# Ordering the first layer norm's statistics on the Activation engine after the start-up fills of the shared work area

A Trainium2 kernel in raw Bass, reviewed for correctness before it was run.

## The reference

~~~python
import numpy as np
import jax
import jax.numpy as jnp
def _softmax(x, axis=-1):
    return jax.nn.softmax(x, axis=axis)
def _gelu(x):
    return jax.nn.gelu(x, approximate=True)
def _silu(x):
    return jax.nn.silu(x)
def _sigmoid(x):
    return jax.nn.sigmoid(x)
def _layernorm(x, axis=-1, eps=1e-05):
    m = jnp.mean(x, axis=axis, keepdims=True)
    v = jnp.var(x, axis=axis, keepdims=True)
    return (x - m) / jnp.sqrt(v + eps)
def _scatter_add(tgt, idx, src, axis=0):
    return tgt.at[idx].add(src)
def _segment_sum(src, seg, n):
    return jax.ops.segment_sum(src, seg, n)
kernel_name = 'mk_gnn_preln_d4_gnn_r8_732382'
def setup_inputs(seed: int=0):
    np.random.seed(seed)
    _w = jnp.asarray
    def _rec_inputs():
        import jax
        import jax.numpy as jnp
        _gk = jax.random.key(seed)
        x = -0.000202 + 1 * jax.random.normal(jax.random.fold_in(_gk, 1), (6250, 128), jnp.float32)
        _s = jax.random.randint(jax.random.fold_in(_gk, 2), (100000,), 0, 6250, jnp.int32)
        _d = jax.random.randint(jax.random.fold_in(_gk, 3), (100000,), 0, 6250, jnp.int32)
        _loop = jnp.arange(6250, dtype=jnp.int32)
        src = jnp.concatenate([_s, _d, _loop])
        dst = jnp.concatenate([_d, _s, _loop])
        _o = jnp.argsort(dst, stable=True)
        src = src[_o]
        dst = dst[_o]
        edge_attr_64 = 0.000189758 + 1.00013 * jax.random.normal(jax.random.fold_in(_gk, 11), (206250, 64), jnp.float32)
        edge_weight = jax.random.uniform(jax.random.fold_in(_gk, 13), (206250,), jnp.float32, 0.0, 0.999998)
        return (x, src, dst, edge_attr_64, edge_weight)
    x, src, dst, edge_attr_64, edge_weight = _rec_inputs()
    def _L0_gnn_setup():
        import jax, jax.numpy as jnp
        import numpy as np
        N, E, D, H = (6250, 100000, 128, 4)
        DH = D // H
        BN_EPS = 1e-05
        key = jax.random.key(seed)
        ks = jax.random.split(key, 16)
        s = 0.02
        inp = {'x': jax.random.normal(ks[0], (N, D), dtype=jnp.float32), 'edge_index': jax.random.randint(ks[1], (2, E), 0, N, dtype=jnp.int64), 'Wk': jax.random.normal(ks[2], (D, D), dtype=jnp.float32) * s, 'bk': jnp.zeros((D,), jnp.float32), 'Wm': jax.random.normal(ks[3], (D, D), dtype=jnp.float32) * s, 'bm': jnp.zeros((D,), jnp.float32), 'Wq': jax.random.normal(ks[4], (D, D), dtype=jnp.float32) * s, 'bq': jnp.zeros((D,), jnp.float32), 'W1': jax.random.normal(ks[5], (D, D), dtype=jnp.float32) * s, 'b1': jnp.zeros((D,), jnp.float32), 'gamma': jnp.ones((D,), jnp.float32), 'beta': jnp.zeros((D,), jnp.float32), 'W2': jax.random.normal(ks[6], (D, D), dtype=jnp.float32) * s, 'b2': jnp.zeros((D,), jnp.float32)}
        return inp
    _L0_gnn_all = _L0_gnn_setup()
    _L0_gnn_in = {k: v for k, v in _L0_gnn_all.items() if k in ('Wk', 'bk', 'Wm', 'bm', 'Wq', 'bq', 'W1', 'b1', 'gamma', 'beta', 'W2', 'b2')}
    del _L0_gnn_all
    def _L1_gnn_setup():
        import jax, jax.numpy as jnp
        import numpy as np
        N_NODES = 6250
        N_EDGES = 100000
        IN_F = 128
        OUT_F = 128
        HEADS = 8
        HEAD_DIM = OUT_F // HEADS
        EDGE_F = 64
        key = jax.random.key(seed)
        ks = jax.random.split(key, 12)
        s = 0.05
        return {'node_features': jax.random.normal(ks[0], (N_NODES, IN_F), jnp.float32), 'edge_index': jax.random.randint(ks[1], (2, N_EDGES), 0, N_NODES, jnp.int32), 'edge_features': jax.random.normal(ks[2], (N_EDGES, EDGE_F), jnp.float32), 'Wq': jax.random.normal(ks[3], (IN_F, OUT_F), jnp.float32) * s, 'bq': jnp.zeros((OUT_F,), jnp.float32), 'Wk': jax.random.normal(ks[4], (IN_F, OUT_F), jnp.float32) * s, 'bk': jnp.zeros((OUT_F,), jnp.float32), 'Wv': jax.random.normal(ks[5], (IN_F, OUT_F), jnp.float32) * s, 'bv': jnp.zeros((OUT_F,), jnp.float32), 'We': jax.random.normal(ks[6], (EDGE_F, HEADS), jnp.float32) * s, 'be': jnp.zeros((HEADS,), jnp.float32), 'Wo': jax.random.normal(ks[7], (OUT_F, OUT_F), jnp.float32) * s, 'bo': jnp.zeros((OUT_F,), jnp.float32)}
    _L1_gnn_all = _L1_gnn_setup()
    _L1_gnn_in = {k: v for k, v in _L1_gnn_all.items() if k in ('Wq', 'bq', 'Wk', 'bk', 'Wv', 'bv', 'We', 'be', 'Wo', 'bo')}
    del _L1_gnn_all
    def _L2_gnn_setup():
        import jax, jax.numpy as jnp
        import numpy as np
        N_NODES = 6250
        N_EDGES = 100000
        IN_F = 128
        OUT_F = 32
        HEADS = 4
        NEG_SLOPE = 0.2
        EPS = 1e-10
        def _xavier(key, shape):
            fan_in, fan_out = (shape[-2], shape[-1])
            bound = float(np.sqrt(6.0 / (fan_in + fan_out)))
            return jax.random.uniform(key, shape, jnp.float32, -bound, bound)
        key = jax.random.key(seed)
        kx, ke, kw, ks, kd = jax.random.split(key, 5)
        x = jax.random.normal(kx, (N_NODES, IN_F), jnp.float32)
        edge_index = jax.random.randint(ke, (2, N_EDGES), 0, N_NODES, jnp.int32)
        W = _xavier(kw, (HEADS, IN_F, OUT_F))
        a_src = _xavier(ks, (HEADS, OUT_F, 1))
        a_dst = _xavier(kd, (HEADS, OUT_F, 1))
        return {'x': x, 'edge_index': edge_index, 'W': W, 'a_src': a_src, 'a_dst': a_dst}
    _L2_gnn_all = _L2_gnn_setup()
    _L2_gnn_in = {k: v for k, v in _L2_gnn_all.items() if k in ('W', 'a_src', 'a_dst')}
    del _L2_gnn_all
    def _L3_gnn_setup():
        import jax, jax.numpy as jnp
        import numpy as np
        N = 12500
        D = 128
        E = 75000
        key = jax.random.key(seed)
        k = jax.random.split(key, 7)
        x = jax.random.normal(k[0], (N, D), dtype=jnp.float32)
        edge_index = jax.random.randint(k[1], (2, E), 0, N, dtype=jnp.int32)
        edge_weight = jax.random.uniform(k[2], (E,), dtype=jnp.float32)
        s = 1.0 / np.sqrt(D)
        W1 = jax.random.uniform(k[3], (D, D), minval=-s, maxval=s, dtype=jnp.float32)
        b1 = jax.random.uniform(k[4], (D,), minval=-s, maxval=s, dtype=jnp.float32)
        W2 = jax.random.uniform(k[5], (D, D), minval=-s, maxval=s, dtype=jnp.float32)
        b2 = jax.random.uniform(k[6], (D,), minval=-s, maxval=s, dtype=jnp.float32)
        return {'x': x, 'edge_index': edge_index, 'edge_weight': edge_weight, 'W1': W1, 'b1': b1, 'W2': W2, 'b2': b2}
    _L3_gnn_all = _L3_gnn_setup()
    _L3_gnn_in = {k: v for k, v in _L3_gnn_all.items() if k in ('W1', 'b1', 'W2', 'b2')}
    del _L3_gnn_all
    return {'x': x, 'src': src, 'dst': dst, 'edge_attr_64': edge_attr_64, 'edge_weight': edge_weight, 'L0_gnn_Wk': _L0_gnn_in['Wk'], 'L0_gnn_bk': _L0_gnn_in['bk'], 'L0_gnn_Wm': _L0_gnn_in['Wm'], 'L0_gnn_bm': _L0_gnn_in['bm'], 'L0_gnn_Wq': _L0_gnn_in['Wq'], 'L0_gnn_bq': _L0_gnn_in['bq'], 'L0_gnn_W1': _L0_gnn_in['W1'], 'L0_gnn_b1': _L0_gnn_in['b1'], 'L0_gnn_gamma': _L0_gnn_in['gamma'], 'L0_gnn_beta': _L0_gnn_in['beta'], 'L0_gnn_W2': _L0_gnn_in['W2'], 'L0_gnn_b2': _L0_gnn_in['b2'], 'L1_gnn_Wq': _L1_gnn_in['Wq'], 'L1_gnn_bq': _L1_gnn_in['bq'], 'L1_gnn_Wk': _L1_gnn_in['Wk'], 'L1_gnn_bk': _L1_gnn_in['bk'], 'L1_gnn_Wv': _L1_gnn_in['Wv'], 'L1_gnn_bv': _L1_gnn_in['bv'], 'L1_gnn_We': _L1_gnn_in['We'], 'L1_gnn_be': _L1_gnn_in['be'], 'L1_gnn_Wo': _L1_gnn_in['Wo'], 'L1_gnn_bo': _L1_gnn_in['bo'], 'L2_gnn_W': _L2_gnn_in['W'], 'L2_gnn_a_src': _L2_gnn_in['a_src'], 'L2_gnn_a_dst': _L2_gnn_in['a_dst'], 'L3_gnn_W1': _L3_gnn_in['W1'], 'L3_gnn_b1': _L3_gnn_in['b1'], 'L3_gnn_W2': _L3_gnn_in['W2'], 'L3_gnn_b2': _L3_gnn_in['b2']}
def reference(x, src, dst, edge_attr_64, edge_weight, L0_gnn_Wk, L0_gnn_bk, L0_gnn_Wm, L0_gnn_bm, L0_gnn_Wq, L0_gnn_bq, L0_gnn_W1, L0_gnn_b1, L0_gnn_gamma, L0_gnn_beta, L0_gnn_W2, L0_gnn_b2, L1_gnn_Wq, L1_gnn_bq, L1_gnn_Wk, L1_gnn_bk, L1_gnn_Wv, L1_gnn_bv, L1_gnn_We, L1_gnn_be, L1_gnn_Wo, L1_gnn_bo, L2_gnn_W, L2_gnn_a_src, L2_gnn_a_dst, L3_gnn_W1, L3_gnn_b1, L3_gnn_W2, L3_gnn_b2):
    import jax
    import jax.numpy as jnp
    def _L0_gnn_ref(x, edge_index, Wk, bk, Wm, bm, Wq, bq, W1, b1, gamma, beta, W2, b2):
        import jax, jax.numpy as jnp
        import numpy as np
        N, E, D, H = (6250, 100000, 128, 4)
        DH = D // H
        BN_EPS = 1e-05
        src = edge_index[0]
        dst = edge_index[1]
        x_i = x[dst]
        x_j = x[src]
        key = (x_i @ Wk + bk).reshape(-1, H, DH)
        msg = (x_j @ Wm + bm).reshape(-1, H, DH)
        query = (x_j @ Wq + bq).reshape(-1, H, DH) / jnp.sqrt(jnp.float32(DH))
        scores = jnp.sum(query * key, axis=2)
        smax = jax.ops.segment_max(scores, src, num_segments=N)
        e = jnp.exp(scores - smax[src])
        ssum = jax.ops.segment_sum(e, src, num_segments=N)
        alpha = e / ssum[src]
        cnt = jax.ops.segment_sum(jnp.ones((scores.shape[0],), jnp.float32), src, num_segments=N)
        alpha = alpha * cnt[src][:, None]
        out_e = (msg * alpha[:, :, None]).reshape(-1, D)
        out = jax.ops.segment_sum(out_e, dst, num_segments=N)
        h = out @ W1 + b1
        mean = jnp.mean(h, axis=0)
        var = jnp.var(h, axis=0)
        h = (h - mean) * jax.lax.rsqrt(var + BN_EPS) * gamma + beta
        h = jax.nn.relu(h)
        return h @ W2 + b2
    def _L1_gnn_ref(node_features, edge_index, edge_features, Wq, bq, Wk, bk, Wv, bv, We, be, Wo, bo):
        import jax, jax.numpy as jnp
        import numpy as np
        N_NODES = 6250
        N_EDGES = 100000
        IN_F = 128
        OUT_F = 128
        HEADS = 8
        HEAD_DIM = OUT_F // HEADS
        EDGE_F = 64
        n_nodes = node_features.shape[0]
        scale = HEAD_DIM ** (-0.5)
        sources = edge_index[0]
        targets = edge_index[1]
        q = (node_features @ Wq + bq).reshape(n_nodes, HEADS, HEAD_DIM)
        k = (node_features @ Wk + bk).reshape(n_nodes, HEADS, HEAD_DIM)
        v = (node_features @ Wv + bv).reshape(n_nodes, HEADS, HEAD_DIM)
        q_t = q[targets]
        k_s = k[sources]
        v_s = v[sources]
        scores = jnp.sum(q_t * k_s, axis=-1) * scale + (edge_features @ We + be)
        max_s = jax.ops.segment_max(scores, targets, num_segments=n_nodes)
        e = jnp.exp(scores - max_s[targets])
        denom = jax.ops.segment_sum(e, targets, num_segments=n_nodes) + 1e-10
        probs = e / denom[targets]
        weighted = (probs[:, :, None] * v_s).reshape(scores.shape[0], -1)
        agg = jax.ops.segment_sum(weighted, targets, num_segments=n_nodes)
        return agg @ Wo + bo
    def _L2_gnn_ref(x, edge_index, W, a_src, a_dst):
        import jax, jax.numpy as jnp
        import numpy as np
        N_NODES = 6250
        N_EDGES = 100000
        IN_F = 128
        OUT_F = 32
        HEADS = 4
        NEG_SLOPE = 0.2
        EPS = 1e-10
        def _xavier(key, shape):
            fan_in, fan_out = (shape[-2], shape[-1])
            bound = float(np.sqrt(6.0 / (fan_in + fan_out)))
            return jax.random.uniform(key, shape, jnp.float32, -bound, bound)
        num_nodes = x.shape[0]
        h = jnp.einsum('ni,hio->nho', x, W)
        src, dst = (edge_index[0], edge_index[1])
        e_src = jnp.einsum('nho,ho->nh', h, a_src[..., 0])
        e_dst = jnp.einsum('nho,ho->nh', h, a_dst[..., 0])
        e = e_src[src] + e_dst[dst]
        e = jnp.where(e >= 0, e, NEG_SLOPE * e)
        seg_max = jax.ops.segment_max(e, dst, num_segments=num_nodes)
        e_max = jnp.maximum(seg_max, 0.0)
        exp_e = jnp.exp(e - e_max[dst])
        sum_exp = jax.ops.segment_sum(exp_e, dst, num_segments=num_nodes)
        alpha = exp_e / (sum_exp[dst] + EPS)
        weighted = alpha[..., None] * h[src]
        out = jax.ops.segment_sum(weighted, dst, num_segments=num_nodes)
        return out.reshape(num_nodes, -1)
    def _L3_gnn_ref(x, edge_index, edge_weight, W1, b1, W2, b2):
        import jax, jax.numpy as jnp
        import numpy as np
        N = 12500
        D = 128
        E = 75000
        row, col = (edge_index[0], edge_index[1])
        msgs = edge_weight[:, None] * x[row]
        agg = jax.ops.segment_sum(msgs, col, num_segments=x.shape[0])
        h = (agg + x) @ W1.T + b1 + agg * x @ W2.T + b2
        out = jax.nn.leaky_relu(h, negative_slope=0.2)
        return out
    edge_index = jnp.stack([src, dst])
    h = jnp.maximum(_layernorm(x, axis=-1), 0.0)
    x = x + _L0_gnn_ref(h, edge_index, L0_gnn_Wk, L0_gnn_bk, L0_gnn_Wm, L0_gnn_bm, L0_gnn_Wq, L0_gnn_bq, L0_gnn_W1, L0_gnn_b1, L0_gnn_gamma, L0_gnn_beta, L0_gnn_W2, L0_gnn_b2)
    h = jnp.maximum(_layernorm(x, axis=-1), 0.0)
    x = x + _L1_gnn_ref(h, edge_index, edge_attr_64, L1_gnn_Wq, L1_gnn_bq, L1_gnn_Wk, L1_gnn_bk, L1_gnn_Wv, L1_gnn_bv, L1_gnn_We, L1_gnn_be, L1_gnn_Wo, L1_gnn_bo)
    h = jnp.maximum(_layernorm(x, axis=-1), 0.0)
    x = x + _L2_gnn_ref(h, edge_index, L2_gnn_W, L2_gnn_a_src, L2_gnn_a_dst)
    h = jnp.maximum(_layernorm(x, axis=-1), 0.0)
    x = x + _L3_gnn_ref(h, edge_index, edge_weight, L3_gnn_W1, L3_gnn_b1, L3_gnn_W2, L3_gnn_b2)
    return x
_drawn_inputs = setup_inputs
def setup_inputs(seed=0):
    import zlib
    import numpy as np
    out = dict(_drawn_inputs(seed))
    spreads = {'L0_gnn_bk': (0.0, 0.8),
     'L0_gnn_bm': (0.0, 0.1),
     'L0_gnn_bq': (0.0, 0.8),
     'L0_gnn_b1': (0.0, 0.8),
     'L0_gnn_gamma': (1.0, 0.2),
     'L0_gnn_beta': (0.0, 0.385),
     'L0_gnn_b2': (0.0, 0.1),
     'L1_gnn_bq': (0.0, 0.8),
     'L1_gnn_bk': (0.0, 0.8),
     'L1_gnn_bv': (0.0, 0.1),
     'L1_gnn_be': (0.0, 0.8),
     'L1_gnn_bo': (0.0, 0.1)}
    factors = {'edge_attr_64': 5.735,
     'L0_gnn_Wk': 6.784,
     'L0_gnn_Wq': 8.0,
     'L1_gnn_Wq': 8.0,
     'L1_gnn_Wk': 8.0,
     'L1_gnn_We': 5.81,
     'L3_gnn_b1': 6.355,
     'L3_gnn_b2': 6.156}
    for name, (base, spread) in spreads.items():
        noise = np.random.default_rng([zlib.crc32(name.encode()), seed]).standard_normal(out[name].shape)
        drawn = base * np.exp(spread * noise) if base else spread * noise
        out[name] = jnp.asarray(drawn.astype(out[name].dtype))
    for name, factor in factors.items():
        out[name] = (out[name] * factor).astype(out[name].dtype)
    return out
~~~

## The kernel before

This version failed with a data race:

~~~text
RaceCondition: Single-core race (core 0)
WRITE(work) without proper synchronization with prior op WRITE(work) which is DVE instruction #23, but this WRITE is only synchronized with DVE instructions through #4.
Prior Instruction I-2850 : DVE Memset out=[dt.float32@work_set+5712:[[14900, 128], [1, 1872]]] mode=Const constant=0  update:S[dummies]++1
Current Instruction I-6043 : ACT Activation wait:S[x_in]>=32 out=[dt.float32@work_set+6144:[[14900, 128], [1, 128]], dt.float32@ln_a_set:[[208, 128], [1, 1]]] in=[dt.float32@xsb_set:[[6656, 128], [1, 128]], 0, 1, 0] func=ActivationFunctionType.Identity  update:S[ln0_sums]++1
~~~

Parts that the change does not touch are left out, as marked.

~~~python
from contextlib import ExitStack
import concourse.bass as bass
from concourse import mybir
F32 = mybir.dt.float32
I32 = mybir.dt.int32
I16 = mybir.dt.int16
BF16 = mybir.dt.bfloat16
ALU = mybir.AluOpType
ACT = mybir.ActivationFunctionType
AX = mybir.AxisListType
P = 128
N, D, E = 6250, 128, 206250
EF = 64
BPG = 4
NG = -(-N // (P * BPG))
NB = NG * BPG
NPAD = NB * P
GN = BPG * P
T = 1612
EP = P * T
K = 13
IT = T // K
assert EP >= E and T % (2 * K) == 0
PADN = 6271
assert N <= PADN < NPAD
C = 2048
LOGC, LOGP = 11, 7
KE = 2 * K
NPAY = EP // (P * KE)
PW = 16
BIG = 1.0e30
H0, H1, H2 = 4, 8, 4
EPS = 1e-5
# ... lines 34 to 55 left out
def graph_layers_kernel(nc, A, out):
    with ExitStack() as ctx:
        def sb(name, shape, dt=F32):
            return ctx.enter_context(nc.sbuf_tensor(name, shape, dt))
        sems = {}
        def S(name):
            if name not in sems:
                sems[name] = ctx.enter_context(nc.semaphore(name))
# ... lines 64 to 70 left out
        def dram(name, shape, dt=F32):
            return nc.dram_tensor(name, shape, dt).ap()
        psB = ctx.enter_context(nc.psum_tensor("psB", [P, 4, 512], F32))
        psR = ctx.enter_context(nc.psum_tensor("psR", [P, 4, 512], F32))
# ... lines 75 to 79 left out
        HEADS_AT = 136 * (K + 1)
# ... lines 81 to 115 left out
        WS = 264
# ... lines 117 to 126 left out
        WORK = 14900
# ... lines 128 to 134 left out
        FM = 136
# ... lines 136 to 152 left out
        X = region[:, 0:C]
        Y = region[:, C:2 * C]
# ... lines 155 to 246 left out
        PB = Pass("pB", H0, 0, True, k0_t, q0_t, qxb_t, 12)
        PA = Pass("pA", H0, 32, False, qm0_t, k0_t, qxa_t, D)
# ... lines 249 to 252 left out
        NN = PADN // P + 1
        SCATTER = 16 * BPG * NG
# ... lines 255 to 288 left out
        CONSTS = 10
# ... lines 290 to 300 left out
        def padding_dve(v):
# ... lines 302 to 305 left out
            nc.vector.memset(eps_t[:, :], EPS).then_inc(S("padded"), 1)
            nc.vector.memset(ctz[:, :], 0.0).then_inc(S("dummies"), 1)
            for o in range(2):
                nc.vector.memset(oth_i[o][:, T:T + 2 * K], 0).then_inc(S("dummies"), 1)
                nc.vector.memset(nt_c[o][:, 0:1], 0.0).then_inc(S("dummies"), 1)
                nc.vector.memset(nt_i[o][:, :], 0).then_inc(S("dummies"), 1)
            nc.vector.memset(nt_b[:, :], 0.0).then_inc(S("dummies"), 1)
            nc.vector.memset(we2[:, :], 0.0).then_inc(S("dummies"), 1)
            nc.vector.memset(pay0[:, :, :], 0.0).then_inc(S("dummies"), 1)
            nc.vector.memset(attr[:, :, :], 0.0).then_inc(S("dummies"), 1)
            nc.vector.memset(pcol_i[:, :], 0).then_inc(S("dummies"), 1)
            nc.vector.memset(pcol_f[:, :], 0.0).then_inc(S("dummies"), 1)
            nc.vector.memset(rst[:, :, :], -BIG).then_inc(S("dummies"), 1)
            nc.vector.memset(dd[:, :, :], -BIG).then_inc(S("dummies"), 1)
            for o in range(2):
                nc.vector.memset(restart[o][:, :, 0:1], -BIG).then_inc(S("dummies"), 1)
            for b in range(2):
                nc.vector.memset(psrow[b], 0.0).then_inc(S("dummies"), 1)
            v.wait_ge(S("consts"), CONSTS)
            q = line(v)
# ... lines 326 to 330 left out
        DUMMIES = 19
        def loads_sp(sp):
# ... lines 333 to 359 left out
            with nc.allow_non_contiguous_dma(reason="a column of 128 values"):
                for j, nm in enumerate(("b1", "gamma", "beta")):
                    load(bncol[:, j:j + 1], A["L0_gnn_" + nm].rearrange("(p a) -> p a", a=1))
            sp.wait_ge(S("dummies"), DUMMIES)
            for j in range(2):
                load(we2[j * EF:(j + 1) * EF, j * 8:(j + 1) * 8], A["L1_gnn_We"])
# ... lines 366 to 376 left out
        NLOADS = 6 + 6 + 3 + 3 + 4 + 2 + 1 + 6
        NDUMMY = 5
# ... lines 379 to 424 left out
        SORT_STEPS = sum(4 + 2 * (k - 1) for k in range(1, LOGC))
# ... lines 426 to 432 left out
        SORT_TURNS = 2 * len(turn_steps)
        SORTED_AT = Y
        class Keys:
            def __init__(self, cur):
                self.cur, self.oth = cur, Y
                self.stages = 0
            def swap(self):
                self.cur, self.oth = self.oth, (X if self.oth is Y else Y)
                self.stages += 1
        def pairs(a, j):
            w = a.rearrange("p (n h s) -> p h n s", h=2, s=1 << j)
            return w[:, 0], w[:, 1]
        def pairs_by_sign(a, j):
            w = a.rearrange("p (g d h s) -> p d h g s", d=2, h=2, s=1 << j)
            return [(w[:, d, 0], w[:, d, 1]) for d in range(2)]
        def turn_half(a, h):
            return a[:, h * (C // 2):(h + 1) * (C // 2)]
        def turn_quarters(a, y):
            return a.rearrange("p (x y n h) -> p y h x n", x=2, y=2, h=2)[:, y]
        def sort_dve(v, o):
            q = Seq(v, S("sort_steps"), o * SORT_STEPS)
            b = Keys(X if o else keyin[0])
            turn = [0]
            def order(to, lo, hi):
                q.did(nc.vector.tensor_tensor(to[0], lo, hi, ALU.min))
                q.did(nc.vector.tensor_tensor(to[1], lo, hi, ALU.max))
            def flip_order(to, held, other):
                q.did(nc.vector.scalar_tensor_tensor(out=to[0], in0=other, scalar=-1.0, in1=held, op0=ALU.mult, op1=ALU.min))
                q.did(nc.vector.scalar_tensor_tensor(out=to[1], in0=other, scalar=-1.0, in1=held, op0=ALU.mult, op1=ALU.max))
            def stage(j):
                order(pairs(b.oth, j), *pairs(b.cur, j))
                b.swap()
                q.wait()
            def flip_signed(to, a, uppers, j):
                (t0, t1), ((lo0, _), (lo1, _)) = pairs_by_sign(to, j), pairs_by_sign(a, j)
                (_, hi0), (_, hi1) = pairs_by_sign(uppers, j)
                flip_order(t0, lo0, hi0)
                flip_order(t1, hi1, lo1)
            def flip_plain(to, a, uppers, j):
                flip_order(pairs(to, j), pairs(a, j)[0], pairs(uppers, j)[1])
            def turned(h):
                v.wait_ge(S("sort_uppers"), o * SORT_TURNS + 2 * turn[0] + h + 1)
            def last_by_halves():
                for h in range(2):
                    order(pairs(turn_half(b.oth, h), 0), *pairs(turn_half(b.cur, h), 0))
                b.swap()
            if o:
                v.wait_ge(S("sort_in"), 16)
            for k in range(1, LOGC):
                flip_signed(b.oth, b.cur, b.cur, k - 1)
                b.swap()
                q.wait()
                for j in reversed(range(k - 1)):
                    stage(j)
                if k == 5 and not o:
                    beside_sort_dve(v)
            flip_plain(b.oth, b.cur, b.cur, LOGC - 1)
            b.swap()
            q.wait()
            for j in reversed(range(1, LOGC - 1)):
                stage(j)
            last_by_halves()
            for lp in range(1, LOGP + 1):
                for h in range(2):
                    turned(h)
                    (flip_signed if lp < LOGP else flip_plain)(turn_half(b.oth, h), turn_half(sum_ps, h), turn_half(uppers, h), lp - 1)
                b.swap()
                q.wait()
                for j in reversed(range(1, lp - 1)):
                    stage(j)
                if lp > 1:
                    for y in range(2):
                        to, a = turn_quarters(b.oth, y), turn_quarters(b.cur, y)
                        order((to[:, 0], to[:, 1]), a[:, 0], a[:, 1])
                    b.swap()
                turn[0] += 1
                for y in range(2):
                    turned(y)
                    order([turn_quarter(b.oth, 2 * x + y) for x in range(2)], turn_quarter(sum_ps, y), turn_quarter(uppers, 2 + y))
                b.swap()
                turn[0] += 1
                q.wait()
                for j in reversed(range(1, LOGC - 1)):
                    stage(j)
                if lp < LOGP:
                    last_by_halves()
                else:
                    stage(0)
            assert q.k == SORT_STEPS, (q.k, SORT_STEPS)
            assert b.cur is SORTED_AT
        def turn_quarter(a, y):
            return a[:, y * (C // 4):(y + 1) * (C // 4)]
        uppers = keyin[0]
        def sort_act(act, o):
            for turn in range(len(turn_steps)):
                back, lp = turn % 2, turn // 2 + 1
                for h in range(2):
                    act.wait_ge(S("sort_turns"), o * SORT_TURNS + 2 * turn + (2 if back and lp == 1 else h + 1))
                    if back:
                        to, a = turn_quarter(uppers, 2 + h), turn_quarter(sum_ps, 2 + h)
                    else:
                        to, a = pairs(turn_half(uppers, h), lp - 1)[1], pairs(turn_half(sum_ps, h), lp - 1)[1]
                    nc.scalar.copy(to, a).then_inc(S("sort_uppers"), 1)
        def sort_pe(pe, o):
            n = sum(range(1, LOGC + 1))
            for turn, steps in enumerate(turn_steps):
                back, lp = turn % 2, turn // 2 + 1
                n += 0 if turn == 0 else lp if back else LOGC
                keys = Y if n % 2 else X
                for h in range(2):
                    pe.wait_ge(S("sort_steps"), o * SORT_STEPS + steps[h])
                    for c in range(C // P):
                        if (c // 4 % 2 if back and lp > 1 else c // 8) == h:
                            ins = nc.tensor.transpose(sum_ps[:, c * P:(c + 1) * P], keys[:, c * P:(c + 1) * P], ident[:, :])
                    ins.then_inc(S("sort_turns"), 1)
        def sort_sp(sp, o):
            if o:
                sp.dma_start(X, keys_dram[1]).then_inc(S("sort_in"), 16)
            else:
                proj0_sp(sp)
                zeros_sp(sp)
            sp.wait_ge(S("sort_steps"), (o + 1) * SORT_STEPS)
            sp.dma_start(sorted_dram[o, :].rearrange("(p c) -> p c", c=C), SORTED_AT).then_inc(S("sort_out"), 16)
            sp.wait_ge(S("sort_out"), o * 16 + 16)
        LN_STEPS = 9
        def proj_on(nm, what, value):
            before = "j1 j2 j3".split().index(nm)
            return S("proj_" + what), value + before * (NG + (what in ("tr", "ht", "psfree", "tabfree")))
        def norm_group(v, nm, g, q, first_write):
            xg = xsb[:, bass.ds(g * BPG, BPG), :]
            bc = lambda k: ln_s[:, k, :].unsqueeze(2).to_broadcast([P, BPG, D])
            k0 = q.k
            q.do(nc.vector.tensor_reduce(ln_s[:, 0, :], xg, AX.X, ALU.add))
            q.do(nc.vector.tensor_scalar(ln_s[:, 1, :], ln_s[:, 0, :], -1.0 / D, None, ALU.mult))
            first_write()
            q.do(nc.vector.tensor_tensor(hst[:, :, :], xg, bc(1), ALU.add))
            q.do(nc.vector.tensor_tensor(hst2[:, :, :], hst[:, :, :], hst[:, :, :], ALU.mult))
            q.do(nc.vector.tensor_reduce(ln_s[:, 0, :], hst2[:, :, :], AX.X, ALU.add))
            nc.vector.tensor_scalar(ln_s[:, 2, :], ln_s[:, 0, :], 1.0 / D, EPS, ALU.mult, ALU.add).then_inc(S("proj_var"), 1)
            v.wait_ge(*proj_on(nm, "sqrt", g + 1))
            q.do(nc.vector.reciprocal(ln_s[:, 1, :], ln_s[:, 3, :]))
            q.do(nc.vector.tensor_tensor(hst[:, :, :], hst[:, :, :], bc(1), ALU.mult))
            q.did(nc.vector.tensor_scalar(hst[:, :, :], hst[:, :, :], 0.0, None, ALU.max))
            assert q.k == k0 + LN_STEPS - 1, q.k
        def sqrt_act(act, nm, g):
            act.wait_ge(*proj_on(nm, "var", g + 1))
            nc.scalar.activation(ln_s[:, 3, :], ln_s[:, 2, :], ACT.Sqrt).then_inc(S("proj_sqrt"), 1)
        PER = LN_STEPS - 1
        def norm_dve(v, nm, g):
            q = group_seq(v, S(nm + "_steps"), g, PER)
            norm_group(v, nm, g, q, lambda: v.wait_ge(*proj_on(nm, "tr", g + 1)))
        def take_dve(v, nm, ncol, g):
            v.wait_ge(*proj_on(nm, "mm", g + 1))
            v.wait_ge(*proj_on(nm, "tabfree", g + 1))
            if nm == "j1":
                ins = nc.vector.tensor_tensor(tab[:, :, 0:ncol], psB[:, :, 0:ncol], bcat1[:, :].unsqueeze(1).to_broadcast([P, BPG, ncol]), ALU.add)
            else:
                ins = nc.vector.tensor_copy(tab[:, :, 0:ncol], psB[:, :, 0:ncol])
            ins.then_inc(S("proj_tab"), 1)
            v.wait_ge(*proj_on(nm, "tab", g + 1))
            v.sem_inc(S("proj_psfree"), 1)
        def proj_pe(pe, nm, w, ncol, g):
            pe.wait_ge(S(nm + "_steps"), g * PER + PER)
            pe.wait_ge(*proj_on(nm, "ht", g + 1))
            for j in range(BPG):
                ins = nc.tensor.transpose(psA[:, j * P:(j + 1) * P], hst[:, j, :], ident[:, :])
            ins.then_inc(S("proj_tr"), 1)
            pe.wait_ge(*proj_on(nm, "ht", g + 2))
            pe.wait_ge(*proj_on(nm, "psfree", g + 1))
            for j in range(BPG):
                ins = nc.tensor.matmul(psB[:, j, 0:ncol], hT[:, 1, j * P:(j + 1) * P], w, start=True, stop=True)
            ins.then_inc(S("proj_mm"), 1)
        def proj_act(act, nm, g):
            sqrt_act(act, nm, g)
            act.wait_ge(*proj_on(nm, "tr", g + 2))
            nc.scalar.copy(hT[:, 1, :], psA[:, :]).then_inc(S("proj_ht"), 1)
        def proj_sp(sp, nm, tabs):
            sp.sem_inc(S("proj_tabfree"), 1)
            with sp.Fori(0, NG) as g:
                if nm == "j3":
                    sp.wait_ge(S(nm + "_steps"), (g + 1) * E2)
                else:
                    sp.wait_ge(*proj_on(nm, "tab", g + 1))
                for t, a, z in tabs:
                    src = hst if nm == "j3" else tab
                    sp.dma_start(grows(t, g), src[:, :, a:z]).then_inc(S(nm + "_out"), 16)
                sp.wait_ge(S(nm + "_out"), g * (16 * len(tabs)) + 16 * len(tabs))
                if nm in SCATTERED:
                    sp.wait_ge(S("scat_out"), g * (16 * BPG) + (SCATTERED.index(nm) * SCATTER + 16 * BPG))
                sp.sem_inc(S("proj_tabfree"), 1)
        def beside_sort_dve(v):
            flag_dve(v)
            q = line(v)
            v.wait_ge(S("sqrt0"), 1)
            q.do(nc.vector.reciprocal(ln_a[:, 2, :], ln_a[:, 3, :]))
            q.do(nc.vector.tensor_tensor(ln_a[:, 0, :], ln_a[:, 1, :], ln_a[:, 2, :], ALU.mult))
            v.sem_inc(S("ln0_by_dve"), 1)
            v.wait_ge(S("loaded"), 16 * NLOADS)
            for j in range(2):
                q.do(nc.vector.tensor_tensor(hst2[:, 0, :], w_2[:, 0:D], avec[:, j, :], ALU.mult))
                q.do(nc.vector.tensor_reduce(w_2[:, D + 4 * j:D + 4 * j + 4], hst2[:, 0, :].rearrange("p (h o) -> p h o", h=H2), AX.X, ALU.add))
        def norm0_act(act):
            act.wait_ge(S("x_in"), 32)
            for j in range(NB):
                nc.scalar.activation(unread[:, j, :], xsb[:, j, :], ACT.Identity, accum_out=ln_a[:, 0, j:j + 1]).then_inc(S("ln0_sums"), 1)
            act.wait_ge(S("ln0_sums"), NB)
            nc.scalar.mul(ln_a[:, 1, :], ln_a[:, 0, :], -1.0 / D).then_inc(S("ln0_mean"), 1)
            act.wait_ge(S("ln0_mean"), 1)
            for j in range(NB):
                nc.scalar.activation(unread[:, j, :], xsb[:, j, :], ACT.Square, bias=ln_a[:, 1, j:j + 1],
                                     accum_out=ln_a[:, 2, j:j + 1]).then_inc(S("ln0_sums"), 1)
            act.wait_ge(S("ln0_sums"), 2 * NB)
            nc.scalar.activation(ln_a[:, 3, :], ln_a[:, 2, :], ACT.Sqrt, scale=1.0 / D, bias=eps_t[:, 0:1]).then_inc(S("sqrt0"), 1)
        def proj0_act(act):
            nc.scalar.mul(wcat0[:, D:2 * D], wcat0[:, D:2 * D], 1.0 / (32 ** 0.5)).then_inc(S("w0_scaled"), 1)
            nc.scalar.mul(bcat0[:, D:2 * D], bcat0[:, D:2 * D], 1.0 / (32 ** 0.5)).then_inc(S("w0_scaled"), 1)
            act.wait_ge(S("ln0_by_dve"), 1)
            def normed(g):
                for j in range(BPG):
                    n = g * BPG + j
                    ins = nc.scalar.activation(hst[:, j, :], xsb[:, n, :], ACT.Relu, scale=ln_a[:, 2, n:n + 1], bias=ln_a[:, 0, n:n + 1])
                ins.then_inc(S("h0_group"), 1)
            normed(0)
            for g in range(NG):
                act.wait_ge(S("tr0"), g + 1)
                nc.scalar.copy(hT[:, 0, :].rearrange("p (j d) -> p j d", d=D), psB[:, :, 3 * D:4 * D]).then_inc(S("ht0"), 1)
                if g < NG - 1:
                    normed(g + 1)
                act.wait_ge(S("mm0"), g + 1)
                if g > 1:
                    act.wait_ge(S(f"j0_out{g % 2}"), 48 * (g // 2))
                nc.scalar.copy(tab0[g % 2], psB[:, :, 0:3 * D]).then_inc(S("raw0"), 1)
        def proj0_pe(pe):
            pe.wait_ge(S("w0_scaled"), 2)
            for g in range(NG):
                pe.wait_ge(S("h0_group"), g + 1)
                for j in range(BPG):
                    ins = nc.tensor.transpose(psB[:, j, 3 * D:4 * D], hst[:, j, :], ident[:, :])
                ins.then_inc(S("tr0"), 1)
                pe.wait_ge(S("ht0"), g + 1)
                if g:
                    pe.wait_ge(S("raw0"), g)
                for j in range(BPG):
                    ins = nc.tensor.matmul(psB[:, j, 0:3 * D], hT[:, 0, j * P:(j + 1) * P], wcat0[:, :], start=True, stop=True)
                ins.then_inc(S("mm0"), 1)
        def proj0_pool(g_):
            for g in range(NG):
                t = tab0[g % 2]
                g_.wait_ge(S("raw0"), g + 1)
                g_.tensor_tensor(t, t, bcat0[:, :].unsqueeze(1).to_broadcast([P, BPG, 3 * D]), ALU.add).then_inc(S("tab0"), 1)
        def proj0_sp(sp):
            for g in range(NG):
                t, out0 = tab0[g % 2], S(f"j0_out{g % 2}")
                sp.wait_ge(S("tab0"), g + 1)
                sp.dma_start(grows(k0_t, g), t[:, :, 0:D]).then_inc(out0, 16)
                sp.dma_start(grows(q0_t, g), t[:, :, D:2 * D]).then_inc(out0, 16)
                sp.dma_start(grows(qm0_t, g)[:, :, 0:2 * D], t[:, :, D:3 * D]).then_inc(out0, 16)
        def proj0_wait(eng):
            for b in range(2):
                eng.wait_ge(S(f"j0_out{b}"), 48 * ((NG + 1 - b) // 2))
        SCATTERED = ["j1", "j2"]
        def scatter_pool(g_, nm, a, z, t):
            base = staged(NG)
            with g_.Fori(0, NG) as g:
                g_.wait_ge(*proj_on(nm, "tab", g + 1))
                g_.sem_inc(S("pool_go"), 1)
                g_.tensor_copy(fe_i[:, :], spos[:, bass.ds(g * BPG, BPG)]).then_inc(S("staged"), 1)
                g_.wait_ge(S("staged"), g + (base + 1))
                g_.sem_inc(S("pool_go"), 1)
                for j in range(BPG):
                    g_.indirect_dma_start(t, bass.IndirectOffsetOnAxis(ap=fe_i[:, j:j + 1], axis=0), tab[:, j, a:z], None)\
                      .then_inc(S("scat_out"), 16)
        def table(what, o):
            return S("tables_made"), 9 + o if what == "cum" else 4 * o + ("segments", "ends", "parts", "masks").index(what) + 1
        def order_sp(sp, o):
            def sorted_keys():
                sp.dma_start(raw, sorted_dram[o, 0:EP].bitcast(I32).rearrange("(p t) -> p t", t=T)).then_inc(S("raw_in"), 16)
            if o == 0:
                sorted_keys()
            else:
                with sp.If(unsorted(sp) > 0):
                    sp.wait_ge(S("keyrow_out"), 16)
                    sorted_keys()
                with sp.If(unsorted(sp) < 1):
                    sp.wait_ge(S("edges_padded"), 2)
                    edges_in(sp, (("dst", seg_i), ("src", oth_i[1])), S("edges_in"))
            sp.wait_ge(*table("segments", o))
            sp.dma_start(keyrow_t[o], seg16).then_inc(S("keyrow_out"), 16)
        def edges_in(sp, what, sem):
            full, rest = E // T, E % T
            for name, dst in what:
                sp.dma_start(dst[0:full, 0:T], A[name][0:full * T].rearrange("(p t) -> p t", t=T)).then_inc(sem, 16)
                sp.dma_start(dst[full:full + 1, 0:rest], A[name][full * T:E].rearrange("(p t) -> p t", p=1)).then_inc(sem, 16)
        PAD_COL, PAD_ROW = E % T, E // T // 32 * 32
        def order_dve(v, o):
            if o == 0:
                q = line(v)
                v.wait_ge(S("raw_in"), 16)
                q.did(nc.vector.tensor_scalar(seg_i[:, :], raw, 13, 0x1FFF, ALU.logical_shift_right, ALU.bitwise_and))
                q.do(nc.vector.tensor_scalar(oth_i[0][:, 0:T], raw, 0x1FFF, 0, ALU.bitwise_and, ALU.bitwise_or))
            else:
                with v.If(unsorted(v) > 0):
                    q = Seq(v, S("decode_steps"))
                    v.wait_ge(S("raw_in"), 32)
                    q.did(nc.vector.tensor_scalar(seg_i[:, :], raw, 18, 0x1FFF, ALU.logical_shift_right, ALU.bitwise_and))
                    q.do(nc.vector.tensor_scalar(oth_i[1][:, 0:T], raw, 0x3FFFF, 0, ALU.bitwise_and, ALU.bitwise_or))
                    q.do(nc.vector.tensor_scalar(seg_i[:, :], seg_i[:, :], 32.0, None, ALU.subtract))
                with v.If(unsorted(v) < 1):
                    nc.vector.memset(seg_i[PAD_ROW:P, PAD_COL:T], PADN).then_inc(S("edges_padded"), 1)
                    nc.vector.memset(oth_i[1][PAD_ROW:P, PAD_COL:T], PADN).then_inc(S("edges_padded"), 1)
                    v.wait_ge(S("edges_in"), 64)
                q = line(v)
                v.wait_ge(S("keyrow_out"), 16)
            q.did(nc.vector.tensor_copy(seg16, seg_i[:, :]))
            q.did(nc.vector.tensor_copy(head_i[o][:, :], seg_i[:, 0:1]))
            q.do(nc.vector.tensor_copy(segf, seg_i[:, :]))
            v.sem_inc(S("tables_made"), 1)
            q.did(nc.vector.tensor_scalar(diag2[:, 0, :], ident[:, :], segf[:, 0:1], None, ALU.mult))
            q.do(nc.vector.tensor_scalar(diag2[:, 1, :], ident[:, :], segf[:, T - 1:T], None, ALU.mult))
            v.sem_inc(S("tables_made"), 1)
            v.wait_ge(S("ends_rows"), o + 1)
            q.do(nc.vector.tensor_copy(firstrow[:, :], psC[:, 0:P]))
        def masks_dve(v, o):
            q = line(v)
            q.do(nc.vector.tensor_scalar(same, segf, segf[:, 0:1], None, ALU.is_equal))
            q.do(nc.vector.tensor_reduce(mcar[:, 0:1], same, AX.X, ALU.add))
            q.do(nc.vector.scalar_tensor_tensor(out=mcar[:, 1:2], in0=nid[:, 0:1], scalar=float(T), in1=mcar[:, 0:1], op0=ALU.mult, op1=ALU.add))
            q.did(nc.vector.tensor_scalar(patch_i[o][:, :], mcar[:, 1:2], -1.0, None, ALU.add))
            q.do(nc.vector.tensor_tensor(same[:, 1:T], segf[:, 1:T], segf[:, 0:T - 1], ALU.is_equal))
            q.did(nc.vector.scalar_tensor_tensor(out=contT[o][:, :], in0=firstrow[:, :], scalar=segf[:, T - 1:T], in1=after[:, :],
                                                 op0=ALU.is_equal, op1=ALU.mult))
            q.do(nc.vector.scalar_tensor_tensor(out=bias2[o][:, :], in0=psC[:, P:2 * P], scalar=segf[:, 0:1], in1=before[:, :],
                                                op0=ALU.is_equal, op1=ALU.mult))
            q.do(nc.vector.tensor_reduce(same[:, 0:1], bias2[o][:, :], AX.X, ALU.max))
            q.did(nc.vector.tensor_scalar(restart[o][:, :, 1:K + 1], same.rearrange("p (n t) -> p n t", t=K), BIG, -BIG, ALU.mult, ALU.add))
            q.do(nc.vector.tensor_scalar(bias2[o][:, :], bias2[o][:, :], BIG, -BIG, ALU.mult, ALU.add))
            if o == 0:
                q.do(nc.vector.tensor_tensor_scan(cnt[:, :], same, ones[:, 0:1].to_broadcast([P, T]), 0.0, ALU.mult, ALU.add))
            v.sem_inc(S("tables_made"), 1)
        def order_pe(pe, o):
            pe.wait_ge(*table("ends", o))
            nc.tensor.matmul(psC[:, 0:2 * P], ones[:, :], diag2[:, :, :].rearrange("p a b -> p (a b)"), start=True, stop=True).then_inc(S("ends_rows"), 1)
        def node_parts_dve(v, o):
            q = line(v)
            if o == 0:
                proj0_wait(v)
                q.did(nc.vector.tensor_scalar(nt_b[:, 0:NB], nid[:, :], 0.5, None, ALU.add))
            q.do(nc.vector.tensor_tensor(cmp_n, firstrow[:, :].unsqueeze(1).to_broadcast([P, NB, P]),
                                         nid[:, :].unsqueeze(2).to_broadcast([P, NB, P]), ALU.is_le))
            q.do(nc.vector.tensor_reduce(nt_q[o][:, :], cmp_n, AX.X, ALU.add))
            q.do(nc.vector.tensor_scalar(nt_q[o][:, :], nt_q[o][:, :], -1.0, 0.0, ALU.add, ALU.max))
            q.do(nc.vector.tensor_copy(nt_i[o][:, 0:NB], nt_q[o][:, :]))
            v.sem_inc(S("tables_made"), 1)
        def node_ends_dve(v, o):
            q = line(v)
            v.wait_ge(S("nt_counted"), (NB, NB + NB2)[o])
            cum = nt_c[o][:, 1:NB + 1]
            q.do(nc.vector.tensor_scalar(cum, cum, 0.5, T / 2, ALU.mult, ALU.add))
            q.do(nc.vector.scalar_tensor_tensor(out=cum, in0=nt_q[o][:, :], scalar=float(T), in1=cum, op0=ALU.mult, op1=ALU.add))
            v.sem_inc(S("tables_made"), 1)
            v.wait_ge(S("nt_prev"), o + 1)
            has, prev, none = nt_f[:, 0, :], nt_f[:, 1, :], nt_f[:, 2, :]
            q.do(nc.vector.tensor_copy(prev, psD[:, 0:NB]))
            q.do(nc.vector.tensor_tensor(has, cum, prev, ALU.is_gt))
            q.did(nc.vector.tensor_scalar(none, nid[:, :], float(EP), None, ALU.add))
            q.do(nc.vector.scalar_tensor_tensor(out=cum, in0=cum, scalar=-float(EP + 1), in1=has, op0=ALU.add, op1=ALU.mult))
            q.did(nc.vector.tensor_scalar(endix[o][:, :], cum, float(EP), None, ALU.add))
            q.do(nc.vector.tensor_tensor(prev, prev, none, ALU.subtract))
            q.do(nc.vector.tensor_tensor(prev, prev, has, ALU.mult))
            q.do(nc.vector.tensor_tensor(spos[:, :], prev, none, ALU.add))
            v.sem_inc(S("nodes_ready"), 1)
        def nodes_pool(g_):
            g_.wait_ge(S("keyrow_out"), 16)
            g_.wait_ge(S("keys_out"), 16)
            g_.wait_ge(*table("parts", 0))
            g_.sem_inc(S("nt_counted0"), 2)
            g_.sem_inc(S("nt_counted1"), 2)
            base = staged(2 * NG)
            with g_.Fori(0, NG) as g:
                for b in range(2):
                    g_.wait_ge(S(f"nt_counted{b}"), g * 2 + 2)
                    g_.sem_inc(S("pool_go"), 1)
                    g_.tensor_copy(half_i[b][:, :], nt_i[0][:, bass.ds(g * BPG + 2 * b, 2)]).then_inc(S("staged"), 1)
                    g_.wait_ge(S("staged"), g * 2 + (base + b + 1))
                    g_.sem_inc(S("pool_go"), 1)
                    for j in range(2):
                        g_.indirect_dma_start(rows4[b][:, j, :], None, keyrow_t[0], bass.IndirectOffsetOnAxis(ap=half_i[b][:, j:j + 1], axis=0))\
                          .then_inc(S(f"nt_in{b}"), 16)
        def count_act(o, n, row):
            nc.scalar.activation(rsign, row, ACT.Sign, scale=-1.0, bias=nt_b[:, bass.ds(n, 1)],
                                 accum_out=nt_c[o][:, bass.ds(n + 1, 1)]).then_inc(S("nt_counted"), 1)
        def nodes_act(act):
            act.wait_ge(*table("parts", 0))
            act.wait_ge(S("dummies"), DUMMIES)
            with act.Fori(0, NG) as g:
                for b in range(2):
                    act.wait_ge(S(f"nt_in{b}"), g * 32 + 32)
                    for j in range(2):
                        n = g * BPG + (2 * b + j)
                        count_act(0, n, rows4[b][:, j, :])
                        act.wait_ge(S("nt_counted"), n + 1)
                    act.sem_inc(S(f"nt_counted{b}"), 2)
        def nodes_pe(pe, o):
# ... lines 836 to 876 left out
        PAY_AT = KE // 2 * P
        PAY_N = KE // 2 * 16
# ... lines 879 to 1702 left out
_INS = ["x", "src", "dst", "edge_attr_64", "edge_weight",
# ... lines 1704 to 1707 left out
def kernel(**inputs):
# ... lines 1709 to 1714 left out
    for name in _INS:
        a = _np.ascontiguousarray(inputs[name])
        arrays[f"in_{name}_dram"] = a
        args[name] = nc.dram_tensor(f"in_{name}_dram", a.shape, _mybir.dt.from_np(a.dtype), kind="ExternalInput").ap()
    out = nc.dram_tensor("out_0_dram", (N, D), F32, kind="ExternalOutput").ap()
# ... lines 1720 to 1723 left out
~~~

## The change

The Activation engine computes the first layer norm's row sums and sums of squares beside the sort. It writes the per-element results into `unread`, a throw-away view of `work`, and keeps only the accumulator outputs in `ln_a`. The change makes `norm0_act` wait until the Vector engine has finished all its start-up memsets, some of which fill parts of the same work area, before the first activation writes there.

~~~diff
--- before.py
+++ after.py
@@ -631,8 +631,9 @@
             for j in range(2):
                 q.do(nc.vector.tensor_tensor(hst2[:, 0, :], w_2[:, 0:D], avec[:, j, :], ALU.mult))
                 q.do(nc.vector.tensor_reduce(w_2[:, D + 4 * j:D + 4 * j + 4], hst2[:, 0, :].rearrange("p (h o) -> p h o", h=H2), AX.X, ALU.add))
         def norm0_act(act):
+            act.wait_ge(S("dummies"), DUMMIES)
             act.wait_ge(S("x_in"), 32)
             for j in range(NB):
                 nc.scalar.activation(unread[:, j, :], xsb[:, j, :], ACT.Identity, accum_out=ln_a[:, 0, j:j + 1]).then_inc(S("ln0_sums"), 1)
             act.wait_ge(S("ln0_sums"), NB)
~~~

## The check

The check is the build for the chip, then a run in the instruction-level simulator with its race detector on. The run must end, and the outputs must be finite and agree with the reference within bounds. The ways it can end:

A. it passes
B. a data race: two accesses to the same memory (SBUF, PSUM or DRAM) that nothing orders, a PSUM bank conflict among them
C. a semaphore race: a wait that different increments can meet, or an increment or clear that is not ordered with a wait and can change what the wait sees
D. deadlock or hang: instructions wait on each other for ever, whether the build finds the cycle, the simulator stops, or the run times out
E. NaN or inf turns up in an output or on the way
F. wrong values: finite, but they differ from the reference by more than the check allows
G. a read of memory that was never written or still holds another tile's data, or an access out of bounds
H. the build refuses the kernel: no space, an operand or instruction that the hardware rules do not allow, or a check of the builder such as low-precision accumulation
I. the chip stops the program with an error

## The review, before the run

**The reported pair.** The memset covers `work` floats 5712 to 7584. The first activation writes 6144 to 6272. `unread[:, j, :]` spans NB·D = 52·128 = 6656 floats, 6144 to 12800, so trips j = 0 to 11 meet that memset. Later trips may meet other start-up fills. One wait before the loop covers every trip and the later Square pass.

**The count.** The increments of `dummies` are:
- `ctz` 1
- two rounds of `oth_i`, `nt_c`, `nt_i` 6
- `nt_b`, `we2`, `pay0`, `attr`, `pcol_i`, `pcol_f`, `rst`, `dd` 8
- `restart` 2
- `psrow` 2

The total is 19, equal to `DUMMIES = 19`. The report also fits: Activation was ordered through #4, `eps_t` is #5 and the 19 dummies are #6 to #24, so #23 is the first `psrow` memset. All 19 come from one in-order engine and each is attached to the memset itself, so value 19 means all have landed. No visible code clears this semaphore or adds to it elsewhere.

**Deadlock.** The 19 memsets come before `v.wait_ge(S("consts"), CONSTS)`, and no wait is visible among them. They need nothing from Activation, Pool or a load. `loads_sp` and `nodes_act` already wait for the same value. `x_in` is a separate DMA semaphore, so waiting on `dummies` first cannot hold it up. The four omitted lines at the head of `padding_dve` could hide a dependency.

**The rest of norm0_act.**
- Identity pass: 52 increments of `ln0_sums`, then `wait_ge(S("ln0_sums"), NB)`. Safe.
- `ln0_mean` is waited on before `ln_a[:, 1, :]` becomes a bias. This matters because program order alone does not protect a read after a write on one engine.
- Square pass: `unread` is rewritten after the first pass was waited for, and the wait for 2·NB precedes the Sqrt. Safe.
- `eps_t` is written before the dummies on the same engine, so the new wait covers it too.
- `sqrt0` gates the Vector engine's reciprocal, and `ln0_by_dve` gates `normed(0)`. Unchanged.
- Numerics are untouched. `unread` results are discarded, and 1/D scaling with `eps_t` matches the reference layer norm.

**Least trusted: the layout of `work` around `psrow`.** The definitions of `region`, `keyin`, `unread` and `psrow` are not shown. `unread` starts at 6144 = 3·C, which suggests `keyin[0]` lies within 0 to 6144.

If `keyin[0]` is the third slot, it fills 4096 to 6144. The first `psrow` memset covers 5712 to 6144 of that. If the pad keys were written earlier in `padding_dve`, 432 columns become zero keys that sort first. The results would then be finite and wrong. If the pads or keys are written after the fills, the overlap is harmless.

The same fills could also race with another engine that builds keys after waiting only on `padded`. The earlier run stopped at `x_in >= 32`, so later conflicts were not exercised. Edge loads and perhaps key building probably came before that point without a report.

**Do the zeros have to survive?** `unread` overwrites 6144 to 7584 of the first `psrow`. If the fill only keeps unread bytes finite, x and its squared deviations serve equally. If a pass needs true zeros there, values go wrong. A single start-up fill in a shared scratch area suggests the first reading.

The added wait closes the reported hazard in full and adds no visible cycle. What remains is doubt about unseen layout.

A 0.48, B 0.23, C 0.02, D 0.03, E 0.04, F 0.14, G 0.04, H 0.01, I 0.01

Forecast: A

## The result

The version failed with a data race.

~~~text
PsumBankConflict: PSUM bank conflict (core 0): Activation READ(psB) and the earlier PE WRITE(psB) both use PSUM bank 0, partitions 0-31, and nothing orders them: the earlier instruction is PE instruction #12 and engine Activation is only synchronized with PE instructions through #11. Two engines may not access one 2048-byte PSUM bank within the same 32-partition quadrant at the same time, reads included and whether or not their bytes overlap (here partitions 0-127 on PE and 0-127 on Activation): the bank is one single-ported RAM per partition and the hardware does not arbitrate. On trn2 the NEFF runs to completion and NRT reports TRAINIUM_NC_ERROR_TYPE_PSUM_COLLISION (NRT_EXEC_COMPLETED_WITH_ERR, code 1004), a colliding read can return corrupted data and a colliding Activation or DVE write is mostly dropped; measured for every pairing of a PE write, an Activation read or write and a DVE read or write in one block, clean across quadrants and across banks. Order the two with a semaphore wait, or put them on different banks. (neuron-cc's scheduler fences such pairs, in a pass concourse does not run; Tile serializes the accesses to each PSUM bank.)
Prior Instruction I-7257 :  PE Matmult wait:S[h0_group]>=2 out=[dt.float32@psB_set+384:[[2048, 128], [1, 128]]] in=[dt.float32@ident_set:[[128, 128], [1, 128]], dt.float32@hst_set:[[512, 128], [1, 128]]] start_tensor_calc=True stop_tensor_calc=True is_transpose=True tile_size=(128, 128) tile_position=(0, 0) 
Current Instruction I-6169 : ACT TensorCopy wait:S[mm0]>=1 out=[dt.float32@tab_set:[[1536, 128], [1, 1536]]] in=[dt.float32@psB_set:[[2048, 128], [512, 4], [1, 384]]]  update:S[raw0]++1
~~~

## The repair

A later version passed the same check. Against the failing version:

~~~diff
--- before.py
+++ after.py
@@ -650,31 +650,31 @@
             act.wait_ge(S("ln0_by_dve"), 1)
             def normed(g):
                 for j in range(BPG):
                     n = g * BPG + j
                     ins = nc.scalar.activation(hst[:, j, :], xsb[:, n, :], ACT.Relu, scale=ln_a[:, 2, n:n + 1], bias=ln_a[:, 0, n:n + 1])
                 ins.then_inc(S("h0_group"), 1)
             normed(0)
             for g in range(NG):
                 act.wait_ge(S("tr0"), g + 1)
-                nc.scalar.copy(hT[:, 0, :].rearrange("p (j d) -> p j d", d=D), psB[:, :, 3 * D:4 * D]).then_inc(S("ht0"), 1)
+                nc.scalar.copy(hT[:, 0, :], psA[:, :]).then_inc(S("ht0"), 1)
                 if g < NG - 1:
                     normed(g + 1)
                 act.wait_ge(S("mm0"), g + 1)
                 if g > 1:
                     act.wait_ge(S(f"j0_out{g % 2}"), 48 * (g // 2))
                 nc.scalar.copy(tab0[g % 2], psB[:, :, 0:3 * D]).then_inc(S("raw0"), 1)
         def proj0_pe(pe):
             pe.wait_ge(S("w0_scaled"), 2)
             for g in range(NG):
                 pe.wait_ge(S("h0_group"), g + 1)
                 for j in range(BPG):
-                    ins = nc.tensor.transpose(psB[:, j, 3 * D:4 * D], hst[:, j, :], ident[:, :])
+                    ins = nc.tensor.transpose(psA[:, j * P:(j + 1) * P], hst[:, j, :], ident[:, :])
                 ins.then_inc(S("tr0"), 1)
                 pe.wait_ge(S("ht0"), g + 1)
                 if g:
                     pe.wait_ge(S("raw0"), g)
                 for j in range(BPG):
                     ins = nc.tensor.matmul(psB[:, j, 0:3 * D], hT[:, 0, j * P:(j + 1) * P], wcat0[:, :], start=True, stop=True)
                 ins.then_inc(S("mm0"), 1)
         def proj0_pool(g_):
             for g in range(NG):
~~~

## Which parts matter

Each of these was run through the same check:

- only the part of the repair at lines 659 to 659 (from `nc.scalar.copy(hT[:, 0, :].rearrange("p (j d) -> p j d", d=D), psB[:, `) of the failing version: read memory that it had not written, or went out of bounds ("RuntimeError: Attempt to read data for psum tensor psR (id: 2) accessed memory that's partially uninitialized")
- only the part of the repair at lines 671 to 671 (from `ins = nc.tensor.transpose(psB[:, j, 3 * D:4 * D], hst[:, j, :], ident[`) of the failing version: read memory that it had not written, or went out of bounds ("RuntimeError: Attempt to read data for psum tensor psB (id: 1) accessed memory that's uninitialized")

## Why

The added wait did its work: the run got past I-6043, where the previous version stopped. It then met an older fault in `proj0_act` and `proj0_pe`, which the change does not touch.

Both stages of this projection share the four banks of `psB`. Each `psB[:, j, :]` is 512 floats, one 2048-byte bank. The PE transposes go to columns 384 to 511 (`psB[:, j, 3 * D:4 * D]`). The matmul results go to columns 0 to 383 (`psB[:, j, 0:3 * D]`). The columns are disjoint but the bank is the same.

On Activation, in code order for trip g = 0:
- it waits `tr0 >= 1` and copies the transposes into `hT`, raising `ht0`;
- it runs `normed(1)`, which raises `h0_group` to 2;
- it waits `mm0 >= 1` and copies `psB[:, :, 0:3 * D]` into `tab0[0]`, raising `raw0`.

On PE:
- at g = 0 it transposes, waits `ht0 >= 1`, runs four matmuls and raises `mm0` with the last;
- at g = 1 it waits only `pe.wait_ge(S("h0_group"), g + 1)`, that is 2, and starts the transposes into `psB`;
- only after those transposes come `pe.wait_ge(S("ht0"), g + 1)` and `pe.wait_ge(S("raw0"), g)`.

So `h0_group >= 2` is raised before Activation's table copy, and `raw0 >= 1` is tested too late. Through `mm0 >= 1` Activation is ordered after the last matmul of g = 0, and the next PE instruction is the first transpose of g = 1. The message says the same: synchronized through #11, conflict with #12. Its fields fit as well. `wait:S[h0_group]>=2` is g = 1, `psB_set+384` is j = 0 in bank 0, and the reader carries `wait:S[mm0]>=1` with `update:S[raw0]++1`. By the code, NG = 13, so the same pair is open at each of the 12 trip boundaries; the run reported the first.

The repair moves the transposes to `psA` and makes the `hT` copy read `psA`. A transpose of trip g + 1 now shares no bank with the copy out of `psB`. Reuse stays ordered: transposes of g + 1 follow the wait `ht0 >= g + 1` at trip g, and matmuls of g + 1 into `psB` follow `raw0 >= g + 1`. This removes the shared bank, so it is a cure and not a silencing of the check.

Both changed lines are needed, as one move. With only the copy changed, the run read uninitialised `psR`, so `psA` appears to be a view of `psR`. With only the transposes changed, the run read uninitialised `psB`. These two runs show that the halves must agree; they stopped on another error and do not test the race itself.

Another repair, inside `proj0_pe` alone, also follows from the code: place `if g: pe.wait_ge(S("raw0"), g)` before the transposes. Activation raises `raw0` to g at trip g - 1, after `mm0 >= g`, which PE has already supplied, so no cycle is visible between these two. It would give up the overlap of transposes with the copy. Not run.

The evidence does not show the definition of `psA` or what orders its other users; the later version's pass covers those.

## On a chip

It could do harm on trn2: the Trainium skill's page "PSUM — Partial Sum Buffer" records that a TensorE write and a ScalarE read in one bank and quadrant at the same time raise `PSUM_COLLISION` (status 1004) and mostly give the reader wrong data, even at disjoint columns. Here the transposes of g = 1 may start as soon as the matmuls of g = 0 are done, just when the copy into `tab0` is released, so an overlap is likely; no chip run is shown.

## The review in hindsight

The review cleared the added wait correctly: 19 increments against `DUMMIES`, and the run did get past the reported pair.

It then stopped at the edge of the edited function: "`sqrt0` gates the Vector engine's reciprocal, and `ln0_by_dve` gates `normed(0)`. Unchanged." The word unchanged stood in for a check of `proj0_act` and `proj0_pe`, which are printed directly below. No PSUM bank was examined, although the bank-sharing pair is there in full. In `proj0_pe` the wait on `raw0` stands after the transposes into `psB[:, j, 3 * D:4 * D]`, while Activation's last copy of the trip still reads `psB[:, :, 0:3 * D]`.

It did note that "later conflicts were not exercised", which was the right warning. It followed that only into the hidden layout around `psrow` and `keyin`, where nothing could be settled, and chose A with 0.23 left on B.

## What to carry to other kernels

When a change clears a race that stopped the run, the code after that point has not been tested by that run; trace what executes next as if it were new. For PSUM, compare accesses by bank and quadrant, not by columns: a PE write to some columns of a bank must be ordered against an Activation read of other columns of that bank in the same quadrant. In a pipelined loop, check that the wait for the consumer's release stands before the first write of the next trip into that bank, not only before the write that reuses the same bytes.
